# A change to a kernel

A Trainium2 kernel in raw Bass. Each change is traced through the code before it is run; then its result is given, and at the end why.

## The inputs

From the reference program:

~~~python
kernel_name = 'mk_vit_tower_d2_tok_img256_r4_8f6474'
~~~

The reference program's inputs, by name, type and shape:

~~~text
x: float32 [128, 1, 64, 1000]
L0_tok_weight: float32 [1600, 64]
L0_tok_bias: float32 [64]
L0_attn_Wq: float32 [64, 64]
L0_attn_Wk: float32 [64, 64]
L0_attn_Wv: float32 [64, 64]
L0_attn_Wo: float32 [64, 64]
L0_ffn_router_w1: float32 [64, 32]
L0_ffn_router_b1: float32 [32]
L0_ffn_router_w2: float32 [32, 6]
L0_ffn_router_b2: float32 [6]
L0_ffn_expert_w1: float32 [6, 64, 64]
L0_ffn_expert_b1: float32 [6, 64]
L0_ffn_expert_w2: float32 [6, 64, 64]
L0_ffn_expert_b2: float32 [6, 64]
L0_ffn_expert_w3: float32 [6, 64, 64]
L0_ffn_expert_b3: float32 [6, 64]
L1_attn_Wq_comp: float32 [64, 64]
L1_attn_Wkv_comp: float32 [64, 64]
L1_attn_Wqc: float32 [64, 48]
L1_attn_Wqr: float32 [64, 16]
L1_attn_Wkc: float32 [64, 48]
L1_attn_Wkr: float32 [64, 16]
L1_attn_Wv: float32 [64, 64]
L1_ffn_router_w: float32 [8, 64]
L1_ffn_w1: float32 [8, 64, 64]
L1_ffn_b1: float32 [8, 64]
L1_ffn_w2: float32 [8, 64, 64]
L1_ffn_b2: float32 [8, 64]
~~~

## The kernel

This version passes the check below. Parts that the changes do not touch are left out, as marked.

~~~python
from contextlib import ExitStack
import concourse.bass as bass
import numpy as np
from concourse import mybir
F32 = mybir.dt.float32
F32R = mybir.dt.float32r
BF16 = mybir.dt.bfloat16
ALU = mybir.AluOpType
ACT = mybir.ActivationFunctionType
AX_X = mybir.AxisListType.X
B = 128
R = 64
T = 1000
PW, SW = 25, 12
L = (T - PW) // SW + 1
D = 64
G = 8
NG = B // G
NPAIR = G // 2
HALF = NPAIR * L
E0, E1 = 6, 8
EP = 8
RH = 32
ROPE0 = 48
EPS = 1e-5
BIG = 1e30
CP = 32
# ... lines 28 to 34 stand in the diff
def constants():
    l = np.arange(L)
    count = np.maximum(l, 1).astype(np.float32)
    relu_mask = (l[:, None] <= l[None, :]).astype(np.float32) / count[None, :]
    causal_bias = np.where(l[None, :] <= l[:, None], 0.0, -BIG).astype(np.float32)
    half = (D - ROPE0) // 2
    theta = (np.float32(1.0) / np.power(np.float32(10000.0), np.arange(half, dtype=np.float32) / np.float32(half))).astype(np.float32)
    angle = (np.arange(L, dtype=np.float32)[:, None] * theta[None, :]).astype(np.float32)
    cos, sin = np.cos(angle).astype(np.float32), np.sin(angle).astype(np.float32)
    rope_c, rope_s = np.ones((2, D, L), np.float32), np.zeros((2, D, L), np.float32)
    for i in range(half):
        rope_c[:, ROPE0 + 2 * i] = rope_c[:, ROPE0 + 2 * i + 1] = cos[:, i]
        rope_s[:, ROPE0 + 2 * i] = -sin[:, i]
        rope_s[:, ROPE0 + 2 * i + 1] = sin[:, i]
    out = {
        "c_ident": np.eye(128, dtype=np.float32),
        "c_relu_mask": relu_mask,
        "c_causal_bias": causal_bias,
        "c_rope_c": rope_c.reshape(2 * D, L),
        "c_rope_s": rope_s.reshape(2 * D, L),
    }
    for tag, E in (("0", E0), ("1", E1)):
        sel = np.zeros((2, 2, CP, E // 2, 2, D), np.float32)
        part = np.zeros((3, CP, 3), np.float32)
        for i in range(3):
            part[i, :, i] = 1.0
# ... lines 61 to 63 left out
        out["c_part" + tag] = part.reshape(NR, 3)
        out["c_first" + tag] = np.tile((E - np.arange(E)).astype(np.float32), (L, 1))
    return out
def in_groups(step, first=0):
    for g in range(first, NG):
        step(g)
def exists(g):
    return 0 <= g < NG
# ... lines 72 to 74 left out
class Chain:
    def __init__(self, eng, sem):
        self.eng, self.sem, self.k = eng, sem, 0
    def mark(self, ins):
        ins.then_inc(self.sem, 1)
# ... lines 80 to 83 left out
    def __call__(self, ins):
        self.mark(ins)
# ... lines 86 to 88 left out
def slots(t, g):
    return t[:, g * G:g * G + G, :]
def slot(t, g, b):
    return t[:, g * G + b, :]
def column(t, g, b):
    return t[:, g * G + b:g * G + b + 1]
def build(nc, A, out):
    with ExitStack() as ctx:
        def sb(name, shape, dt=F32):
            return ctx.enter_context(nc.sbuf_tensor(name, shape, dt))
        psum = ctx.enter_context(nc.psum_tensor("bank", [128, 8, 512], F32))
        banks = [psum[:, i, :] for i in range(8)]
        h = sb("h", [L, B, D])
        stats = sb("stats", [L, B, 6])
        mean = sb("mean", [L, B])
        rstd = sb("rstd", [L, B])
        tmp = sb("tmp", [L, 3, B])
        centred = sb("centred", [L, G, D])
        ident = sb("ident", [128, 128])
        ident16 = sb("ident16", [128, 128], BF16)
        def sem(name):
            return ctx.enter_context(nc.semaphore(name))
# ... lines 111 to 119 stand in the diff
        stage_rope_attention(nc, banks, h, stats, ident, attn[1], norm[2], norm[3], Z)
        stage_moe(nc, psum, h, stats, ident, ident16, 1, moe[1], norm[3], None, Z, out)
def zeroed_tiles(sb, sem):
    Z = Tiles()
    Z.z = [sb(f"z{p}", [128, NPAIR, 2, L]) for p in (0, 1)]
    Z.v = [sb(f"v{p}", [128, NPAIR * 2 * D]) for p in range(4)]
    Z.pt = [sb(f"pt{p}", [128, G, L]) for p in (0, 1)]
    Z.cp = sb("cp", [L, 2 * G, 3, CP], BF16)
    Z.ct = [sb(f"ct{p}", [128, G, L], BF16) for p in (0, 1)]
# ... lines 129 to 171 stand in the diff
                    W.clear(pool)
                for f in range(AHEAD):
                    following.normalise(pool, f)
            @block.scalar
            def _(act):
                for s in (0, 1):
                    act.dma_start(weight[s * R:(s + 1) * R, :, :], w).then_inc(weights, 16)
                for s in (0, 1):
# ... lines 180 to 195 stand in the diff
                def turn(u):
                    if u == 0:
                        pe.wait_ge(consts, 3 * 16)
                    if u >= 1:
                        pe.wait_ge(stored, u)
                    for s in (0, 1):
                        pe.wait_ge(activated, 2 * u + 1 + s)
# ... lines 203 to 229 stand in the diff
                    if u in MULTIPLY_IN:
                        k = MULTIPLY_IN.index(u)
                        for i in (0, 1):
                            attn[i].multiply(pe, k, banks[6 + i])
# ... lines 234 to 268 stand in the diff
                            attn[i].place(dve, k, banks[6 + i])
                    if u in PREPARE_IN:
# ... lines 271 to 277 stand in the diff
        self.h, self.stats, self.mean, self.rstd, self.tmp, self.centred = shared
        self.xn = xn
        self.delay = delay
        self.own, self.varied = sem(name + "_own"), sem(name + "_varied")
        self.rooted, self.scaled = sem(name + "_rooted"), sem(name + "_scaled")
        self.shifted, self.normed = sem(name + "_shifted"), sem(name + "_normed")
        self.k = 0
    def link(self, dve, ins):
        self.k += 1
        ins.then_inc(self.own, 1)
        dve.wait_ge(self.own, self.k)
    def vary(self, dve, half):
        cols = slice(half * B // 2, (half + 1) * B // 2)
        even, odd = self.stats[:, cols, 1], self.stats[:, cols, 4]
        var, d, q = (self.tmp[:, i, cols] for i in range(3))
        n = D // 2
        self.link(dve, dve.tensor_tensor(d, even, odd, ALU.subtract))
        self.link(dve, dve.scalar_tensor_tensor(var, d, float(n * n) / D / D, d, ALU.mult, ALU.mult))
        self.link(dve, dve.tensor_tensor(q, self.stats[:, cols, 2], self.stats[:, cols, 5], ALU.add))
        self.link(dve, dve.scalar_tensor_tensor(var, q, 1.0 / D, var, ALU.mult, ALU.add))
        dve.tensor_scalar(var, var, EPS, None, ALU.add).then_inc(self.varied, 1)
        self.link(dve, dve.tensor_tensor(d, even, odd, ALU.add))
        self.link(dve, dve.tensor_scalar(self.mean[:, cols], d, 0.5, None, ALU.mult))
    def root(self, act, half):
        cols = slice(half * B // 2, (half + 1) * B // 2)
        act.wait_ge(self.varied, half + 1)
        act.activation(self.rstd[:, cols], self.tmp[:, 0, cols], ACT.Sqrt).then_inc(self.rooted, 1)
    def invert(self, dve, half):
        cols = slice(half * B // 2, (half + 1) * B // 2)
        var, d, q = (self.tmp[:, i, cols] for i in range(3))
        rstd = self.rstd[:, cols]
# ... lines 309 to 311 left out
        self.link(dve, dve.tensor_tensor(q, d, d, ALU.mult))
        self.link(dve, dve.tensor_tensor(q, q, var, ALU.mult))
        self.link(dve, dve.tensor_scalar(q, q, -0.5, 1.5, ALU.mult, ALU.add))
        dve.tensor_tensor(rstd, d, q, ALU.mult).then_inc(self.scaled, 1)
    def rows(self, g):
        return self.xn[g % 3][:].rearrange("p (b d) -> p b d", d=D)
    def normalise(self, pool, g):
        pool.wait_ge(self.scaled, 2 if g >= NG // 2 else 1)
        wait(pool, self.normed, g)
        mean, rstd = (t[:, G * g:G * g + G].unsqueeze(2) for t in (self.mean, self.rstd))
        pool.tensor_tensor(self.centred[:], slots(self.h, g), mean.broadcast_to([L, G, D]), ALU.subtract).then_inc(self.shifted, 1)
        pool.wait_ge(self.shifted, g + 1)
        pool.tensor_tensor(self.rows(g), self.centred[:], rstd.broadcast_to([L, G, D]), ALU.mult).then_inc(self.normed, 1)
    @staticmethod
    def after_dve(dve, g, mine, following):
        if mine is not None and g == 0:
            for b in range(G):
                ins = dve.bn_stats(slot(mine.stats, NG - 1, b), slot(mine.h, NG - 1, b))
            mine.link(dve, ins)
# ... lines 331 to 334 left out
        if following is not None and g == 10:
            if mine is not None:
                dve.wait_ge(mine.normed, NG // 2)
            following.vary(dve, 0)
        if following is not None and g == 12:
            following.invert(dve, 0)
    @staticmethod
    def after_act(act, g, mine, following):
        if mine is not None and g == 1 + mine.delay:
            mine.root(act, 1)
        if following is not None and g == 11:
            following.root(act, 0)
def relu_weights(nc, A, sb, sem, ident):
# ... lines 348 to 353 left out
    loaded, cleared, in_bank, placed = sem("ra_loaded"), sem("ra_cleared"), sem("ra_in_bank"), sem("ra_placed")
# ... lines 355 to 357 left out
    def load(eng):
        for i, n in enumerate(("L0_attn_Wq", "L0_attn_Wk", "L0_attn_Wv", "L0_attn_Wo")):
            eng.dma_start(raw[:, i, :], A[n]).then_inc(loaded, 16)
        eng.dma_start(W.mask[:], A["c_relu_mask"]).then_inc(loaded, 16)
    def multiply(pe, k, bank):
        if k == 0:
            pe.wait_ge(loaded, 5 * 16)
            for s in (0, 1):
                pe.matmul(bank[s * D:(s + 1) * D, s * D:(s + 1) * D], raw[:, 0, :], raw[:, 1, :], start=True, stop=True)
            pe.transpose(bank[0:D, 3 * D:4 * D], raw[:, 3, :], ident[0:D, 0:D]).then_inc(in_bank, 1)
# ... lines 368 to 380 left out
    W.clear, W.load, W.multiply, W.place = clear, load, multiply, place
    return W
def rope_weights(nc, A, sb, sem, ident):
# ... lines 384 to 389 left out
    W.bias = sb("sa_bias", [L, L])
    loaded, cleared, in_bank, placed = sem("sa_loaded"), sem("sa_cleared"), sem("sa_in_bank"), sem("sa_placed")
    def clear(pool):
        pool.memset(W.w[:], 0.0).then_inc(cleared, 1)
    def load(eng):
        for i, n in enumerate(("L1_attn_Wq_comp", "L1_attn_Wkv_comp")):
            eng.dma_start(comp[:, i, :], A[n]).then_inc(loaded, 16)
        for i, n in enumerate(("L1_attn_Wqc", "L1_attn_Wkc")):
            eng.dma_start(heads[:, i, 0:ROPE0], A[n]).then_inc(loaded, 16)
        for i, n in enumerate(("L1_attn_Wqr", "L1_attn_Wkr")):
            eng.dma_start(heads[:, i, ROPE0:D], A[n]).then_inc(loaded, 16)
        eng.dma_start(heads[:, 2, :], A["L1_attn_Wv"]).then_inc(loaded, 16)
        eng.dma_start(W.rope[:, 0, :], A["c_rope_c"]).then_inc(loaded, 16)
        eng.dma_start(W.rope[:, 1, :], A["c_rope_s"]).then_inc(loaded, 16)
        eng.dma_start(W.bias[:], A["c_causal_bias"]).then_inc(loaded, 16)
    def multiply(pe, k, bank):
        if k == 0:
            pe.wait_ge(loaded, 10 * 16)
            for i in (0, 1):
                mm = pe.transpose(bank[0:D, D * i:D * i + D], comp[:, i, :], ident[0:D, 0:D])
# ... lines 410 to 416 left out
    def place(dve, k, bank):
# ... lines 418 to 422 left out
        for s in (0, 1):
            rows, cols = slice(s * D, (s + 1) * D), slice(s * D, (s + 1) * D)
            for i, at in ((0, 0), (1, 1), (2, 4)):
                dve.tensor_copy(W.w[rows, at, cols], bank[rows, D * i:D * i + D])
# ... lines 427 to 429 left out
    W.clear, W.load, W.multiply, W.place = clear, load, multiply, place
    return W
def stage_relu_attention(nc, banks, h, stats, ident, W, mine, following, Z):
    with ExitStack() as ctx:
        def sb(name, shape, dt=F32):
            return ctx.enter_context(nc.sbuf_tensor(name, shape, dt))
        def sem(name):
            return ctx.enter_context(nc.semaphore("ra_" + name))
        xt = [sb(f"ra_xt{p}", [128, HALF]) for p in (0, 1)]
        x_bank, q_bank, v_bank, s_bank, o_bank = banks[0], banks[1], banks[2], banks[3:5], banks[5:7]
# ... lines 440 to 450 left out
        added = sem("added")
        with nc.Block() as block:
            @block.gpsimd
            def _(pool):
# ... lines 455 to 457 left out
                def step(f):
                    wait(pool, x_turned, f - 2)
                    mine.normalise(pool, f)
                in_groups(step, AHEAD)
# ... lines 462 to 468 left out
                for f in range(AHEAD):
                    following.normalise(pool, f)
            @block.scalar
            def _(act):
                def copy_x(g):
                    act.wait_ge(x_turned, g + 1)
                    act.activation(xt[g % 2][:], x_bank[:, 0:HALF], ACT.Copy).then_inc(x_ready, 1)
                def copy_qv(g):
# ... lines 477 to 480 left out
                    for s in (0, 1):
                        rows = slice(s * D, (s + 1) * D)
                        act.activation(qz[g % 2][rows, :, s, :], q_bank[rows, 0:HALF].rearrange("p (j l) -> p j l", l=L), ACT.Copy).then_inc(q_ready, 1)
# ... lines 484 to 487 left out
                    act.activation(v[g % 3][0:L, :], v_bank[0:L, :], ACT.Copy).then_inc(v_ready, 1)
# ... lines 489 to 491 left out
                def step(g):
                    if exists(g + 2):
                        copy_x(g + 2)
                    if exists(g + 1):
                        copy_qv(g + 1)
                    LayerNorm.after_act(act, g, mine, following)
                in_groups(step)
            @block.tensor
            def _(pe):
                def turn(g):
                    pe.wait_ge(normed, g + 1)
                    wait(pe, x_ready, g)
                    for j in range(NPAIR):
                        mm = pe.transpose(x_bank[:, L * j:L * j + L], mine.rows(g)[:, 2 * j:2 * j + 2, :], ident[0:L, 0:L])
                    mm.then_inc(x_turned, 1)
                def project(g):
                    pe.wait_ge(x_ready, g + 1)
                    wait(pe, q_ready, 2 * g)
                    pe.matmul(q_bank[:, 0:HALF], W.qk[:], xt[g % 2][:], start=True, stop=True).then_inc(q_done, 1)
                    wait(pe, v_ready, g)
                    for j in range(NPAIR):
                        mm = pe.matmul(v_bank[0:L, 128 * j:128 * j + 128], xt[g % 2][:, L * j:L * j + L], W.vo[:], start=True, stop=True)
                    mm.then_inc(v_done, 1)
                def mix(g):
                    pe.wait_ge(v_ready, g + 1)
                    pe.wait_ge(weighed, 2 * g + 2)
                    wait(pe, added, g - 1)
# ... lines 519 to 524 left out
                def step(g):
                    pe.wait_ge(q_ready, 2 * g + 2)
                    for c in (0, 1):
                        wait(pe, weighed, 2 * g - 1 + c)
                        for j in (2 * c, 2 * c + 1):
                            mm = pe.matmul(s_bank[c][0:L, (j % 2) * 2 * L:(j % 2 + 1) * 2 * L], xt[g % 2][:, L * j:L * j + L],
                                           qz[g % 2][:, j, :, :], start=True, stop=True)
                        mm.then_inc(scored, 1)
                    if exists(g + 2):
                        turn(g + 2)
                    if exists(g + 1):
                        project(g + 1)
                    if exists(g - 1):
                        mix(g - 1)
                in_groups(step)
                mix(NG - 1)
            @block.vector
            def _(dve):
# ... lines 543 to 545 left out
                def add(g):
                    dve.wait_ge(mixed, g + 1)
                    dve.tensor_tensor(slots(h, g), o_bank[g % 2][0:L, :].rearrange("p (b d) -> p b d", d=D), slots(h, g), ALU.add).then_inc(added, 1)
                def statistics(g):
                    dve.wait_ge(added, g + 1)
                    for b in range(G):
                        dve.bn_stats(slot(stats, g, b), slot(h, g, b))
                def step(g):
                    for c in (0, 1):
                        dve.wait_ge(scored, 2 * g + 1 + c)
                        wait(dve, mixed, g - 1)
                        dve.scalar_tensor_tensor(
                            pt[g % 2][0:L, NPAIR * c:NPAIR * c + NPAIR, :], s_bank[c][0:L, 0:HALF].rearrange("p (b l) -> p b l", l=L), 0.0,
                            W.mask[:].unsqueeze(1).broadcast_to([L, NPAIR, L]), ALU.max, ALU.mult).then_inc(weighed, 1)
                    if exists(g - 2):
                        statistics(g - 2)
                    if exists(g - 1):
                        add(g - 1)
                    LayerNorm.after_dve(dve, g, mine, following)
# ... lines 565 to 567 left out
def stage_rope_attention(nc, banks, h, stats, ident, W, mine, following, Z):
    with ExitStack() as ctx:
        def sb(name, shape, dt=F32):
            return ctx.enter_context(nc.sbuf_tensor(name, shape, dt))
        def sem(name):
            return ctx.enter_context(nc.semaphore("sa_" + name))
        w, rope, bias = W.w, W.rope, W.bias
# ... lines 575 to 608 left out
        shared = sem("shared")
        scaled = sem("scaled")
        added = sem("added")
        SCALE = float(D) ** -0.5
        with nc.Block() as block:
            @block.gpsimd
            def _(pool):
# ... lines 616 to 619 left out
                def rotate(g):
# ... lines 621 to 625 left out
                    pool.tensor_tensor(q[p][:], turn_c[:, 0], turn_s[:, 0], ALU.add).then_inc(rotated, 1)
                    pool.wait_ge(rotated, 3 * g + 1)
                    for s in (0, 1):
                        ins = pool.tensor_tensor(kz[p][s * D:(s + 1) * D, :, s, :], turn_c[s * D:(s + 1) * D, 1],
                                                 turn_s[s * D:(s + 1) * D, 1], ALU.add)
                        ins.then_inc(rotated, 1)
                def step(g):
                    rotate(g)
                    if exists(g + 3):
                        normal(g + 3)
                    else:
                        f = g + 3 - NG
                        pool.wait_ge(rotated, 3 * g + 3)
                        following.normalise(pool, f)
                        pool.wait_ge(following.normed, f + 1)
                in_groups(step)
            @block.scalar
            def _(act):
                def copy_x(g):
                    act.wait_ge(x_turned, g + 1)
                    act.activation(xt[g % 2][:], xo_bank[:, 0:HALF], ACT.Copy).then_inc(x_ready, 1)
                def copy_v(g):
                    act.wait_ge(v_done, g + 1)
                    wait(act, mixed, g - 3)
                    act.activation(v[g % 4][0:L, :], v_bank[0:L, :], ACT.Copy).then_inc(v_ready, 1)
                def copy_p(g):
                    act.wait_ge(p_turned, g + 1)
                    wait(act, mixed, g - 1)
                    for c in (0, 1):
                        act.activation(pt[g % 2][0:L, NPAIR * c:NPAIR * c + NPAIR, :], p_bank[c][0:L, 0:HALF].rearrange("p (b l) -> p b l", l=L),
                                       ACT.Copy).then_inc(p_ready, 1)
                def raise_(g):
                    act.wait_ge(shifted, g + 1)
                    wait(act, p_turned, g - 1)
                    wait(act, shared, g - 1)
# ... lines 661 to 669 left out
                def step(g):
                    if exists(g - 1):
                        copy_p(g - 1)
                    if exists(g + 3):
                        copy_x(g + 3)
                    raise_(g)
                    if exists(g + 2):
                        copy_v(g + 2)
                    LayerNorm.after_act(act, g, mine, following)
# ... lines 679 to 681 left out
            def _(pe):
# ... lines 683 to 735 left out
                def step(g):
                    if exists(g + 1):
                        score(g)
                    if exists(g - 1):
                        turn_p(g - 1)
                    if g == NG - 2:
                        score(NG - 1)
                    if exists(g + 3):
                        turn(g + 3)
                    if exists(g + 2):
                        project(g + 2)
                    if exists(g - 1):
                        mix(g - 1)
                    if exists(g + 2):
                        project_v(g + 2)
# ... lines 751 to 754 left out
            def _(dve):
                def rope_parts(g):
                    dve.wait_ge(qk_done, g + 1)
                    wait(dve, rotated, 3 * g)
                    for i in (0, 1):
                        ins = dve.tensor_tensor(turn_c[:, i], qk_bank[i][:, 0:HALF].rearrange("p (j l) -> p j l", l=L),
                                                rope[:, 0, :].unsqueeze(1).broadcast_to([128, NPAIR, L]), ALU.mult)
                    ins.then_inc(cos_done, 1)
                    dve.wait_ge(sw_done, g + 1)
                    for i in (0, 1):
                        ins = dve.tensor_tensor(turn_s[:, i], sw_bank[i][:, 0:HALF].rearrange("p (j l) -> p j l", l=L),
                                                rope[:, 1, :].unsqueeze(1).broadcast_to([128, NPAIR, L]), ALU.mult)
                    ins.then_inc(sin_done, 1)
                def mask(g):
                    for c in (0, 1):
                        dve.wait_ge(scored, 2 * g + 1 + c)
                        dve.tensor_tensor(masked[g % 2][:, NPAIR * c:NPAIR * c + NPAIR, :], s_bank[c][0:L, 0:HALF].rearrange("p (b l) -> p b l", l=L),
                                          bias[:].unsqueeze(1).broadcast_to([L, NPAIR, L]), ALU.add).then_inc(biased, 1)
# ... lines 773 to 775 left out
                    dve.tensor_scalar(low[g % 2][:], top[:], -SCALE, None, ALU.mult).then_inc(shifted, 1)
                def add(g):
                    dve.wait_ge(raised, G * g + G)
                    dve.reciprocal(share[:], total[g % 2][:]).then_inc(shared, 1)
                    dve.wait_ge(shared, g + 1)
                    dve.wait_ge(mixed, g + 1)
                    dve.tensor_tensor(mixed_sb[:], xo_bank[0:L, :].rearrange("p (b d) -> p b d", d=D),
                                      share[:].unsqueeze(2).broadcast_to([L, G, D]), ALU.mult).then_inc(scaled, 1)
                    dve.wait_ge(scaled, g + 1)
                    dve.tensor_tensor(slots(h, g), mixed_sb[:], slots(h, g), ALU.add).then_inc(added, 1)
                def statistics(g):
                    dve.wait_ge(added, g + 1)
# ... lines 788 to 791 left out
                def step(g):
                    if exists(g + 1):
                        mask(g)
                    if g == NG - 2:
                        mask(NG - 1)
                    if exists(g + 2):
                        rope_parts(g + 2)
                    if exists(g - 2):
                        statistics(g - 2)
                    if exists(g - 1):
                        add(g - 1)
                    LayerNorm.after_dve(dve, g, mine, following)
# ... lines 804 to 806 left out
def moe_weights(nc, A, sb, sem, layer):
    last = layer == 1
    E = E1 if last else E0
# ... lines 810 to 821 left out
    W.part = sb(tag + "part", [NR, 3])
    W.sel_raw = sb(tag + "sel_raw", [128, NP * 128])
    W.sel = sb(tag + "sel", [128, NP * 128], BF16)
    W.first = sb(tag + "first", [L, E])
# ... lines 826 to 830 left out
    W.loaded, W.cleared, W.prepared = sem(tag + "loaded"), sem(tag + "cleared"), sem(tag + "prepared")
# ... lines 832 to 837 left out
    def load(eng):
        def get(dst, src):
            W.n_loads += 1
            eng.dma_start(dst, src).then_inc(W.loaded, 16)
        w_in, b_in = A["L1_ffn_w1" if last else "L0_ffn_expert_w1"], A["L1_ffn_b1" if last else "L0_ffn_expert_b1"]
        w_out, b_out = A["L1_ffn_w2" if last else "L0_ffn_expert_w3"], A["L1_ffn_b2" if last else "L0_ffn_expert_b3"]
        eng.wait_ge(W.cleared, len(zeroed))
        with nc.allow_non_contiguous_dma(reason="small biases"):
            for s in (0, 1):
                get(W.w1[s * D:(s + 1) * D, :, :], w_in.rearrange("e d h -> d e h"))
                get(W.b1[s * D:(s + 1) * D, :], b_in.rearrange("(k e) h -> e h k", e=2)[s])
                get(W.wo[s * D:(s + 1) * D, :, :], w_out.rearrange("(k e) h d -> e h k d", e=2)[s])
            for r in range(3):
                for i in range(3):
                    get(W.bo_raw[r * CP + i * EP:r * CP + i * EP + E, :], b_out)
            get(W.part[:], A[f"c_part{layer}"])
            get(W.sel_raw[:], A[f"c_sel{layer}"])
            get(W.first[:], A[f"c_first{layer}"])
            for s in (0, 1):
                if last:
                    get(W.wr[s * D:(s + 1) * D, s * EP:s * EP + E], A["L1_ffn_router_w"].rearrange("e d -> d e"))
                else:
                    get(W.wr[s * D:(s + 1) * D, s * RH:(s + 1) * RH], A["L0_ffn_router_w1"])
                    get(W.b2[s * D:(s + 1) * D, :], A["L0_ffn_expert_b2"].rearrange("(k e) h -> e h k", e=2)[s])
                    get(W.br1[s * RH:(s + 1) * RH, :], A["L0_ffn_router_b1"].rearrange("(r a) -> r a", a=1))
                    get(W.wr2[s * RH:(s + 1) * RH, s * EP:s * EP + E], A["L0_ffn_router_w2"])
                    get(W.wr2[2 * RH:2 * RH + 1, s * EP:s * EP + E], A["L0_ffn_router_b2"].rearrange("(a e) -> a e", a=1))
            if not last:
                for e in range(E):
                    s = e % 2
                    get(W.w2[s * D:(s + 1) * D, e // 2, s * D:(s + 1) * D], A["L0_ffn_expert_w2"][e])
    def prepare(dve):
        done = 0
        def link(ins):
            nonlocal done
            done += 1
            ins.then_inc(W.prepared, 1)
            dve.wait_ge(W.prepared, done)
        dve.wait_ge(W.loaded, W.n_loads * 16)
        link(dve.tensor_copy(W.sel[:], W.sel_raw[:]))
        for j in range(3):
            src = W.bo_raw if j == 0 else W.bo_rest
# ... lines 880 to 887 left out
    W.clear, W.load, W.prepare = clear, load, prepare
    return W
def stage_moe(nc, psum, h, stats, ident, ident16, layer, W, mine, following, Z, out):
    last = layer == 1
    E = E1 if last else E0
# ... lines 893 to 901 left out
    with ExitStack() as ctx:
        def sb(name, shape, dt=F32):
            return ctx.enter_context(nc.sbuf_tensor(f"m{layer}_{name}", shape, dt))
        def sem(name):
            return ctx.enter_context(nc.semaphore(f"m{layer}_{name}"))
# ... lines 907 to 945 left out
        added = sem("added")
        chain = sem("chain")
        sent = [sem(f"sent{p}") for p in (0, 1)] if last else None
        with nc.Block() as block:
            @block.sync
            def _(sp):
                if last:
                    dst = out.rearrange("b l d -> l b d")
                    def step(g):
                        sp.wait_ge(added, g + 1)
                        sp.dma_start(dst[:, G * g:G * g + G, :], fin[g % 2][:]).then_inc(sent[g % 2], 16)
                    in_groups(step)
                    for p in (0, 1):
                        sp.wait_ge(sent[p], NG // 2 * 16)
            @block.gpsimd
            def _(pool):
                def step(f):
                    wait(pool, x_turned, f - 2)
                    mine.normalise(pool, f)
# ... lines 965 to 970 left out
            def _(act):
                def copy_x(f):
# ... lines 973 to 977 left out
                    act.activation(xt[f % len(xt)][:], front[:, 0:HALF], ACT.Copy).then_inc(x_ready, 1)
                def router_hidden(f):
                    act.wait_ge(r_done, f + 1)
                    wait(act, routed, f)
                    act.activation(rh[0:2 * RH, :], front[0:2 * RH, 0:HALF], ACT.Relu, bias=W.br1[:]).then_inc(r_ready, 1)
# ... lines 983 to 991 left out
                def combine(g):
                    act.wait_ge(c_turned, g + 1)
                    wait(act, o_done, g - 1)
                    act.activation(ct[g % 2][0:NR, :, :], back[0:NR, 0:G * L // 2].bitcast(BF16).rearrange("p (b l) -> p b l", l=L),
                                   ACT.Copy).then_inc(c_ready, 1)
                def hidden1(g, k):
# ... lines 998 to 1000 left out
                    act.activation(h1[n % RING][:], h1_bank, ACT.Gelu if last else ACT.Relu, bias=W.b1[:, k:k + 1]).then_inc(h1_ready, 1)
                def hidden2(g, k):
# ... lines 1003 to 1005 left out
                    act.activation(h2[n % RING][:], h2_bank, ACT.Relu, bias=W.b2[:, k:k + 1]).then_inc(h2_ready, 1)
                def output(g):
                    act.wait_ge(o_done, g + 1)
                    wait(act, o_turned, g)
                    act.activation(osb[:], o_bank[:, 0:HALF], ACT.Copy).then_inc(o_ready, 1)
# ... lines 1011 to 1022 left out
                def step(g):
                    f = g + FRONT
                    for k in range(NP):
                        if k < LAST:
                            hidden1(g, k + 1)
                        elif exists(g + 1):
                            hidden1(g + 1, 0)
                        if k == 0 and exists(f) and not last:
                            copy_x(f)
                        if not last:
                            hidden2(g, k)
                            if k == 0 and exists(f):
                                router_hidden(f)
                            if k == 0 and exists(g - 1):
                                output(g - 1)
                            if (g % 2, k) == (0, 2) and exists(g + 2):
                                exponents(g // 2 + 1)
                        if (g % 2, k) == SECOND and exists(g + 1):
                            weight_of_second(g // 2 + 1)
                        if k == COMBINE and exists(g + 1):
                            combine(g + 1)
                        if k == COMBINE and exists(f + 1) and last:
                            copy_x(f + 1)
                    LayerNorm.after_act(act, g, mine, following)
# ... lines 1047 to 1050 left out
            def _(pe):
# ... lines 1052 to 1060 left out
                def router(f):
                    pe.wait_ge(x_ready, f + 1)
                    pe.matmul(front[0:2 * RH, 0:HALF], W.wr[:], xt[f % len(xt)][:], start=True, stop=True).then_inc(r_done, 1)
# ... lines 1064 to 1072 left out
                def turn_combine(g):
                    pe.wait_ge(cp_ready, g // 2 + 1)
                    if g >= 2:
                        pe.wait_ge(added, g - 1)
# ... lines 1077 to 1115 left out
                def sum_pair(g, k):
# ... lines 1117 to 1119 left out
                    for s in (0, 1):
                        cols = slice(s * D, (s + 1) * D)
# ... lines 1122 to 1128 left out
                def finish_sum(g):
                    for s in (0, 1):
                        cols = slice(s * D, (s + 1) * D)
# ... lines 1132 to 1138 left out
                def turn_output(g):
# ... lines 1140 to 1144 left out
                    if g == NG - 1:
                        pe.wait_ge(added, g)
# ... lines 1147 to 1215 left out
            def _(dve):
# ... lines 1217 to 1220 left out
                def take_logits(f):
# ... lines 1222 to 1228 left out
                    dve.tensor_tensor(here, bank, wide(top[:, f % 2, :], G), ALU.subtract).then_inc(lg_read, 1)
                def route(n, k):
                    src = lg[n % 2] if last else ev
# ... lines 1232 to 1245 left out
                    if k == 1:
# ... lines 1247 to 1250 left out
                        ins = dve.tensor_reduce(second, rest[:], AX_X, ALU.max)
                        if last:
                            ins.then_inc(exp_in, 1)
                            dve.wait_ge(exp_in, n + 1)
                        else:
                            ch(ins)
                            dve.scalar_tensor_tensor(small[:, 3, :], second, -1.0, small[:, 6, :], ALU.add, ALU.mult).then_inc(exp_in, 1)
# ... lines 1258 to 1275 left out
                    if k >= 5:
                        i = k - 5
                        wait(dve, c_turned, 2 * n)
                        at = slice(i * EP, i * EP + E)
                        ins = dve.tensor_copy(cp[:, :, :, at], (cw if i == 0 else rest)[:].unsqueeze(2).broadcast_to([L, 2 * G, 3, E]))
                        if i == 2:
                            ins.then_inc(cp_ready, 1)
# ... lines 1283 to 1285 left out
                def weigh(g, k):
# ... lines 1287 to 1290 left out
                    src = h1 if last else h2
                    dve.tensor_tensor(hm[k][:], cb_bank, src[n % RING][:], ALU.mult).then_inc(hm_ready, 1)
                def output(g):
                    dve.wait_ge(o_done, g + 1)
                    wait(dve, o_turned, g)
                    dve.tensor_tensor(osb[:], o_banks[0], xt[g % len(xt)][:], ALU.add).then_inc(o_even, 1)
                    dve.wait_ge(o_even, g + 1)
                    dve.tensor_tensor(osb[:], o_banks[1], osb[:], ALU.add).then_inc(o_ready, 1)
                def residual(g):
# ... lines 1300 to 1302 left out
                    dst = fin[g % 2][:] if last else slots(h, g)
# ... lines 1304 to 1315 left out
                def step(g):
                    f = g + FRONT
                    n = g // 2 + 1
                    for k in range(NP):
                        if k == 1:
                            if last and exists(g - 1):
                                output(g - 1)
                            if exists(f):
                                take_logits(f)
                        if k == 2 and exists(g - 1):
                            residual(g - 1)
                        if exists(2 * n):
                            for r in ROUTE.get((g % 2, k), ()):
                                route(n, r)
                        if not last and g % 2 == 0 and k < 2 and exists(g - 3 + k):
                            statistics(g - 3 + k)
                        if not last and g == NG - 1 and k == 0:
                            statistics(g - 2)
                        weigh(g, k)
                    LayerNorm.after_dve(dve, g, mine, following)
# ... lines 1336 to 1348 left out
def kernel(**inputs):
# ... lines 1350 to 1352 left out
    arrays, A = {}, {}
    for name in _INS:
        a = np.ascontiguousarray(inputs[name])
        arrays[f"in_{name}_dram"] = a
        A[name] = nc.dram_tensor(f"in_{name}_dram", a.shape, mybir.dt.from_np(a.dtype), kind="ExternalInput").ap()
    for name, a in constants().items():
        arrays[f"{name}_dram"] = np.ascontiguousarray(a)
        A[name] = nc.dram_tensor(f"{name}_dram", a.shape, mybir.dt.from_np(a.dtype), kind="ExternalInput").ap()
# ... lines 1361 to 1364 left out
~~~

## The check

Each version is built for the chip and then run in the instruction-level simulator with its race detector on. The run must end, and the outputs must be finite and agree with the reference within bounds. A version can fail by a data race, a semaphore race, a deadlock, NaN or inf, wrong values, a read of memory that it has not written, or a refusal by the build. The simulator fills memory that was never written with NaN and refuses most reads of bytes that still belong to an earlier tile.

## Change 1, to the kernel above

~~~diff
--- before.py
+++ after.py
@@ -28,7 +28,8 @@
 NR = 3 * CP
 UNIT = 16
 NU = B // UNIT
-NBLOCK = L + (PW - 1) // SW
+HP = L // 2
+SLOTS = 5
 LOAD_IN, MULTIPLY_IN, PREPARE_IN = {0: (0, 1), 1: (2,), 2: (3,)}, (2, 3), (4, 5)
 RING = 3
 AHEAD = 3
@@ -111,9 +112,15 @@
         attn = [relu_weights(nc, A, sb, sem, ident), rope_weights(nc, A, sb, sem, ident)]
         moe = [moe_weights(nc, A, sb, sem, layer) for layer in (0, 1)]
         shared = (h, stats, mean, rstd, tmp, centred)
-        xn = [[sb(f"xn{i}{p}", [L, G * D]) for p in range(3)] for i in (0, 1)]
-        norm = [LayerNorm(sem, f"ln{i}", shared, xn[i % 2], i == 1) for i in range(4)]
-        stage_patches(nc, A, banks, h, stats, ident, ident16, attn, moe, norm[0])
+        def layer_norm(i, xn):
+            return LayerNorm(sem, f"ln{i}", shared, xn, i == 1)
+        def normalised(i):
+            return [sb(f"xn{i}{p}", [L, G * D]) for p in range(3)]
+        xn = [normalised(0)]
+        norm = [layer_norm(0, xn[0])]
+        stage_patches(nc, A, psum, banks, h, stats, ident, ident16, attn, moe, norm[0])
+        xn.append(normalised(1))
+        norm += [layer_norm(i, xn[i % 2]) for i in (1, 2, 3)]
         Z = zeroed_tiles(sb, sem)
         stage_relu_attention(nc, banks, h, stats, ident, attn[0], norm[0], norm[1], Z)
         stage_moe(nc, psum, h, stats, ident, ident16, 0, moe[0], norm[1], norm[2], Z, None)
@@ -129,43 +136,53 @@
     Z.rh = sb("rh", [2 * RH + 1, HALF])
     Z.pool_cleared, Z.dve_cleared = sem("z_pool_cleared"), sem("z_dve_cleared")
     return Z
-def stage_patches(nc, A, banks, h, stats, ident, ident16, attn, moe, following):
+def stage_patches(nc, A, psum, banks, h, stats, ident, ident16, attn, moe, following):
     with ExitStack() as ctx:
         def sb(name, shape, dt=F32):
             return ctx.enter_context(nc.sbuf_tensor(name, shape, dt))
         def sem(name):
             return ctx.enter_context(nc.semaphore(name))
         x = A["x"].rearrange("(k s) o r t -> (s o r) k t", s=2)
-        image = [sb(f"image{p}", [128, NPAIR, T]) for p in range(3)]
-        cols = [sb(f"cols{p}", [128, SW, UNIT // 2, NBLOCK]) for p in (0, 1)]
+        image = [sb(f"image{p}", [128, 2, T]) for p in range(SLOTS)]
+        fore = [sb(f"fore{p}", [128, SW, UNIT // 2, HP]) for p in (0, 1)]
+        mid = [sb(f"mid{p}", [128, SW, UNIT // 2, HP]) for p in (0, 1)]
+        aft = sb("aft", [128, SW, UNIT // 2, HP])
+        ends = [sb(f"ends{p}", [128, 2, UNIT // 2, HP]) for p in (0, 1)]
         weight = sb("tok_weight", [128, PW, D])
+        w_sum = sb("tok_weight_sum", [128, SW, D])
         bias = sb("tok_bias", [128, 1])
+        both = sb("tok_both", [128, 2, NPAIR * HP])
         fm = [[sb(f"tok_fm{p}{s}", [128, HALF]) for s in (0, 1)] for p in (0, 1)]
-        loaded = [[sem(f"image_loaded{p}{q}") for q in (0, 1)] for p in range(3)]
+        loaded = [sem(f"image_loaded{p}") for p in range(SLOTS)]
         weights, consts = sem("weights_loaded"), sem("consts_loaded")
-        parted = sem("image_parted")
+        copied, parted, behind = sem("image_copied"), sem("image_parted"), sem("image_behind")
+        weighted = sem("weights_summed")
         summed = sem("patches_summed")
+        shared = sem("patches_shared")
+        added = sem("patches_added")
         activated = sem("patches_activated")
         turned = sem("patches_turned")
         stored = sem("patches_stored")
         own = sem("patches_own")
-        sum_bank = [banks[0:2], banks[2:4]]
         turn_bank = banks[4:6]
         w = A["L0_tok_weight"].rearrange("(r c) d -> r c d", c=PW)
         b1 = A["L0_tok_bias"].rearrange("(d a) -> d a", a=1)
+        def blocks(pairs, n):
+            first = (0, 0, SW, 2 * SW - 8)[n]
+            at = n * SW - first
+            return pairs[:, :, first:first + 2 * SW * HP].rearrange("p k (m c) -> p c k m", c=2 * SW)[:, at:at + (SW if n < 3 else 1)]
+        def sums(u):
+            return psum[:, 2 * (u % 2):2 * (u % 2) + 2, 0:3 * HALF // 2]
+        def parts(u, s):
+            return sums(u)[:, s, :].rearrange("p (a m) -> p a m", a=3)[:, 0:3:2, :]
         with nc.Block() as block:
             @block.sync
             def _(sp):
-                def load(g):
-                    for q in (0, 1):
-                        sp.dma_start(image[g % 3][:, 2 * q:2 * q + 2, :], x[:, NPAIR * g + 2 * q:NPAIR * g + 2 * q + 2, :]).then_inc(loaded[g % 3][q], 16)
-                for g in range(3):
-                    load(g)
-                def step(g):
-                    if exists(g + 3):
-                        sp.wait_ge(parted, 2 * g + 2)
-                        load(g + 3)
-                in_groups(step)
+                for i in range(4 * NU):
+                    if i >= SLOTS:
+                        sp.wait_ge(behind, i - SLOTS + 1)
+                        sp.wait_ge(copied, i - SLOTS + 1)
+                    sp.dma_start(image[i % SLOTS][:], x[:, 2 * i:2 * i + 2, :]).then_inc(loaded[i % SLOTS], 16)
             @block.gpsimd
             def _(pool):
                 for W in (*attn, *moe):
@@ -180,16 +197,41 @@
                     act.dma_start(bias[s * D:(s + 1) * D, :], b1).then_inc(consts, 16)
                 act.dma_start(ident[:], A["c_ident"]).then_inc(consts, 16)
                 act.wait_ge(consts, 3 * 16)
+                def store(u):
+                    act.wait_ge(turned, u + 1)
+                    for s in (0, 1):
+                        ins = act.activation(h[:, UNIT * u + s:UNIT * u + UNIT:2, :], turn_bank[s][0:L, :].rearrange("p (b d) -> p b d", d=D), ACT.Copy)
+                    ins.then_inc(stored, 1)
+                def copy(u, q):
+                    i, k = 4 * u + q, 2 * q
+                    act.wait_ge(loaded[i % SLOTS], i // SLOTS * 16 + 16)
+                    if u >= 2:
+                        act.wait_ge(summed, u - 1)
+                    src = image[i % SLOTS][:]
+                    act.activation(mid[u % 2][:, :, k:k + 2, :], blocks(src, 1), ACT.Copy)
+                    for a in (0, 1):
+                        ins = act.activation(ends[u % 2][:, a, k:k + 2, :], blocks(src, 2 + a)[:, 0], ACT.Copy)
+                    ins.then_inc(copied, 1)
+                for q in range(4):
+                    copy(0, q)
                 for u in range(NU):
+                    if u + 1 < NU:
+                        for q in range(4):
+                            copy(u + 1, q)
                     act.wait_ge(summed, u + 1)
-                    if u >= 2:
-                        act.wait_ge(turned, u - 1)
+                    if u >= 1:
+                        act.wait_ge(added, 2 * u)
+                    act.activation(both[:], sums(u)[:, :, HALF // 2:HALF], ACT.Copy).then_inc(shared, 1)
                     for s in (0, 1):
-                        act.activation(fm[u % 2][s][:], sum_bank[u % 2][s][:, 0:HALF], ACT.Gelu, bias=bias[:]).then_inc(activated, 1)
+                        act.wait_ge(added, 2 * u + 1 + s)
+                        act.activation(fm[u % 2][s][:], fm[u % 2][s][:], ACT.Gelu, bias=bias[:]).then_inc(activated, 1)
+                    if u >= 1:
+                        store(u - 1)
                     for W in LOAD_IN.get(u, ()):
                         (*attn, *moe)[W].load(act)
                     for g in (2 * u, 2 * u + 1):
                         LayerNorm.after_act(act, g, None, following)
+                store(NU - 1)
             @block.tensor
             def _(pe):
                 pe.wait_ge(weights, 2 * 16)
@@ -203,27 +245,31 @@
                         for j in range(NPAIR):
                             mm = pe.transpose(turn_bank[s][0:L, 128 * j:128 * j + 128], fm[u % 2][s][:, L * j:L * j + L], ident[:])
                     mm.then_inc(turned, 1)
-                def window(u, c, s, t, j0, j1):
-                    m = c // SW
-                    return pe.matmul(sum_bank[u % 2][s][t * D:(t + 1) * D, L * j0:L * j1], weight[s * R:(s + 1) * R, c, :],
-                                     cols[u % 2][s * R:(s + 1) * R, c % SW, 2 * j0 + t:2 * j1:2, m:m + L],
-                                     start=(c == 0), stop=(c == PW - 1))
+                def products(u, at, weights, tile, n, more):
+                    for c in range(n):
+                        for s in (0, 1):
+                            for t in (0, 1):
+                                pe.matmul(sums(u)[t * D:(t + 1) * D, s, HALF // 2 * at:HALF // 2 * (at + 1)], weights[s * R:(s + 1) * R, c, :],
+                                          tile[s * R:(s + 1) * R, c, t:UNIT // 2:2, :], start=(c == 0), stop=(c == n - 1 and not more))
+                def last_column(u, at, a):
+                    for s in (0, 1):
+                        for t in (0, 1):
+                            mm = pe.matmul(sums(u)[t * D:(t + 1) * D, s, HALF // 2 * at:HALF // 2 * (at + 1)], weight[s * R:(s + 1) * R, PW - 1, :],
+                                           ends[u % 2][s * R:(s + 1) * R, a, t:UNIT // 2:2, :], start=False, stop=True)
+                    return mm
                 for u in range(NU):
+                    if u >= 2:
+                        pe.wait_ge(added, 2 * u - 2)
                     if u == 0:
-                        for j in (0, 2):
-                            pe.wait_ge(parted, j + 2)
-                            for c in range(PW):
-                                for s in (0, 1):
-                                    for t in (0, 1):
-                                        mm = window(u, c, s, t, j, j + 2)
-                    else:
-                        pe.wait_ge(parted, 4 * u + 4)
-                        if u >= 2:
-                            pe.wait_ge(activated, 2 * u - 2)
-                        for c in range(PW):
-                            for s in (0, 1):
-                                for t in (0, 1):
-                                    mm = window(u, c, s, t, 0, NPAIR)
+                        pe.wait_ge(weighted, 2)
+                    pe.wait_ge(copied, 4 * u + 4)
+                    products(u, 1, w_sum, mid[u % 2], SW, False)
+                    pe.wait_ge(parted, 4 * u + 4)
+                    products(u, 0, weight[:, 0:SW, :], fore[u % 2], SW, True)
+                    last_column(u, 0, 0)
+                    pe.wait_ge(behind, 4 * u + 4)
+                    products(u, 2, weight[:, SW:2 * SW, :], aft, SW, True)
+                    mm = last_column(u, 2, 1)
                     mm.then_inc(summed, 1)
                     if u >= 1:
                         turn(u - 1)
@@ -234,35 +280,51 @@
                 turn(NU - 1)
             @block.vector
             def _(dve):
-                def part(g, q):
-                    u, k = g // 2, NPAIR * (g % 2) + 2 * q
-                    dve.wait_ge(loaded[g % 3][q], g // 3 * 16 + 16)
+                def part(u, q):
+                    i, k = 4 * u + q, 2 * q
+                    dve.wait_ge(loaded[i % SLOTS], i // SLOTS * 16 + 16)
                     if u >= 2:
                         dve.wait_ge(summed, u - 1)
-                    src, dst = image[g % 3][:, 2 * q:2 * q + 2, :], cols[u % 2][:, :, k:k + 2, :]
-                    dve.tensor_copy(dst[:, :, :, 0:NBLOCK - 1], src[:, :, 0:(NBLOCK - 1) * SW].rearrange("p k (m c) -> p c k m", c=SW))
-                    dve.tensor_copy(dst[:, 0, :, NBLOCK - 1:NBLOCK], src[:, :, (NBLOCK - 1) * SW:(NBLOCK - 1) * SW + 1]).then_inc(parted, 1)
-                def store(u):
-                    dve.wait_ge(turned, u + 1)
+                    src = image[i % SLOTS][:]
+                    dve.tensor_tensor(fore[u % 2][:, :, k:k + 2, :], blocks(src, 0), blocks(src, 1), ALU.subtract).then_inc(parted, 1)
+                def part_behind(u, q):
+                    i, k = 4 * u + q, 2 * q
+                    if u >= 1:
+                        dve.wait_ge(summed, u)
+                    src = image[i % SLOTS][:]
+                    dve.tensor_tensor(aft[:, :, k:k + 2, :], blocks(src, 1), blocks(src, 2), ALU.subtract).then_inc(behind, 1)
+                def add(u):
+                    dve.wait_ge(shared, u + 1)
+                    if u >= 2:
+                        dve.wait_ge(turned, u - 1)
                     for s in (0, 1):
-                        ins = dve.tensor_copy(h[:, UNIT * u + s:UNIT * u + UNIT:2, :], turn_bank[s][0:L, :].rearrange("p (b d) -> p b d", d=D))
-                    ins.then_inc(stored, 1)
+                        dve.tensor_tensor(fm[u % 2][s][:].rearrange("p (m a) -> p a m", a=2), parts(u, s),
+                                          both[:, s, :].unsqueeze(1).broadcast_to([128, 2, NPAIR * HP]), ALU.add).then_inc(added, 1)
                 def statistics(g):
                     dve.wait_ge(stored, g // 2 + 1)
                     for b in range(G):
                         dve.bn_stats(slot(stats, g, b), slot(h, g, b))
-                for i in range(4):
-                    part(i // 2, i % 2)
+                for q in range(4):
+                    part(0, q)
+                    part_behind(0, q)
+                    if q == 0:
+                        dve.wait_ge(weights, 2 * 16)
+                        dve.tensor_tensor(w_sum[:], weight[:, 0:SW, :], weight[:, SW:2 * SW, :], ALU.add).then_inc(weighted, 1)
+                        dve.wait_ge(weighted, 1)
+                        dve.tensor_scalar(weight[:, SW:2 * SW, :], weight[:, SW:2 * SW, :], -1.0, None, ALU.mult).then_inc(weighted, 1)
                 dve.wait_ge(consts, 3 * 16)
                 dve.tensor_copy(ident16[:], ident[:]).then_inc(own, 1)
                 for u in range(NU):
                     if u + 1 < NU:
-                        for i in range(4):
-                            part(2 * u + 2 + i // 2, i % 2)
+                        for q in range(4):
+                            part(u + 1, q)
                     if u >= 1:
-                        store(u - 1)
                         statistics(2 * u - 2)
                         statistics(2 * u - 1)
+                    if u + 1 < NU:
+                        for q in range(4):
+                            part_behind(u + 1, q)
+                    add(u)
                     if u in MULTIPLY_IN:
                         k = MULTIPLY_IN.index(u)
                         for i in (0, 1):
@@ -271,7 +333,6 @@
                         moe[PREPARE_IN.index(u)].prepare(dve)
                     for g in (2 * u, 2 * u + 1):
                         LayerNorm.after_dve(dve, g, None, following)
-                store(NU - 1)
                 statistics(NG - 2)
 class LayerNorm:
     def __init__(self, sem, name, shared, xn, delay):
~~~

### Trace

1. Diff by hunk.
- Constants: `NBLOCK` goes; `HP = L // 2` and `SLOTS = 5` arrive.
- `build`: `xn1*` and norms 1 to 3 are created after the patch stage, which now also receives `psum`.
- Tiles: five two-pair images; `fore`, `mid`, `aft` and `ends` replace `cols`; `tok_weight_sum` and `tok_both` are new.
- Semaphores: `copied`, `behind`, `weighted`, `shared`, `added` are new; `loaded` is one per slot.
- Sync: 32 loads gated on `behind` and `copied`.
- Scalar: gains `copy`, the `both` read and `store`.
- Tensor: three product groups per bank.
- Vector: gains subtractions, the weight sum and negation, and `add`; loses `store`.

2. Arithmetic. L = (1000-25)//12+1 = 82, HP = 41, HALF = 328, NU = 8. With e, o, e' as consecutive 12-sample blocks, the even output is W0·e + W1·o + w24·x[24m+24], and the odd one is W0·o + W1·e' + w24·x[24m+36]. The group at=1 gives (W0+W1)·o, at=0 gives W0(e-o), and at=2 gives -W1(o-e'). The sums match.
In `blocks`, n=2 slices 12:996 at offset 12, so x[24+24m]. For n=3 the slice is 16:1000 at offset 20, so x[36+24m], with a last index of 996. Both lie within the 1000 samples.

3. Do the outputs land in the right columns? A product covers 4·41 = 164 columns, and 3·164 = 492 fits a 512-word bank. `fm` is viewed as `"p (m a) -> p a m"`, so column 2(41j+m)+a = 82j+2m+a, which is pair j, row l. The pattern `t:UNIT // 2:2` maps image pair 2j+t to partition half t. `h[:, UNIT * u + s:UNIT * u + UNIT:2, :]` then receives batch 16u+4j+2t+s, in agreement with the view of `x`.

4. Do the three groups in one bank damage each other through cleared bits? Order on the tensor queue is at=1 whole, then at=0 with its last column, then at=2 with its last column. The Trainium skill's PSUM page states that `first_mm` clears bits and not data over bank × quadrants written. Each group is complete before the next one starts there, so the finished sums stay. Row half s writes only bank s of the pair, so different row tiles do not share a bank.

5. Operands. `add` takes one input from PSUM (`parts`) and one from SBUF (`both`), which satisfies the one-PSUM-input limit. The subtractions use three free dimensions, [12, 2, 41]. `copy` and `both` are scalar copies with fp32 outputs in SBUF.

6. Space in bytes. New patch tiles: images 40000, fore and mid 62976, aft 15744, ends 5248, sum 3072, both 1312, together 128352. The old images and `cols` were 48000+64512 = 112512. Deferring `xn1` returns 6144, so growth is 9696. Shared tiles (41216), `xn0` (6144), `tok_weight` (6400) and `fm` (5248) bring the stage to about 187400 without the attention and expert weights. Several of those allocations are left out, so the total cannot be formed. At some 22 to 23 KB for them, the total would be under but near about 208 KiB. No refusal can be concluded.

7. Image slots. Load i into slot i%5 waits for `behind` and `copied` at i-4, which mark image i-5 as finished by `part_behind` and `copy`. Its `fore` read is earlier on the strictly FIFO vector queue. Can the load ring stall `part(u+1, q)`? Image 4u+4+q needs `behind` ≥ 4u+q, so at most image 4u+2 of unit u, processed in an earlier vector trip. The ring does not block.

8. Weights. The sum finishes (`weighted` 1) before the in-place negation, and the tensor engine waits for 2 before its first product. `weight[:, PW-1]` is column 24, outside the negated range 12:24.

9. First trip, u=0. Vector: parts of unit 0 and weights, then `part(1, q)` for images 4 to 7, then `part_behind(1, q)` after `summed` ≥ 1, then `add(0)` after `shared` ≥ 1. Scalar: `copy(0)`, `copy(1)`, `summed` ≥ 1, `both` (shared=1), then `added` ≥ 1 and ≥ 2 with the two Gelus (activated=2). There is no `store`, since `if u >= 1` is false. Everything here can proceed, ending with added=2.

10. Tensor, u=1: inputs are present once `part_behind(1, 3)` is done, so summed=2. `turn(0)` waits for `activated` 1 and 2, both reached, and raises `turned` to 1, subject to the partly omitted body. Nothing is stuck on this engine yet.

11. Second trip, u=1. Who raises `stored` to 1, and when? Vector order in the loop: `part(2, q)`, whose wait `summed` ≥ 1 is met, then `statistics(0)`, which begins `dve.wait_ge(stored, g // 2 + 1)`, i.e. `stored` ≥ 1. Only after both `statistics` calls come `part_behind(2, q)` and `add(1)`.
`stored` is incremented only in the scalar function `store`. Scalar order at u=1: `copy(2)`, `summed` ≥ 2, `added` ≥ 2 (met), `both` (shared=2), then `act.wait_ge(added, 2 * u + 1 + s)` with value 3. Only after those two Gelus does `if u >= 1: store(u - 1)` run.
`added` stands at 2 and reaches 3 only through `add(1)`, which is queued behind `statistics(0)`.

12. Is there a way out of that cycle? Vector waits for `stored` ≥ 1 from `store(0)`; scalar must first pass `added` ≥ 3 from `add(1)`; `add(1)` is behind the vector wait. Both waits are on in-order queues, and no other printed line increments either semaphore. In the old code `store(u - 1)` ran on the vector engine immediately before `statistics`, so the wait could be met; moving it to the scalar engine after the Gelus of unit u closes the loop. Timing plays no part.

13. Remaining places, briefly. `both` is rewritten only after `added` ≥ 2u; the unit 2 sums reuse banks 0 and 1 after `added` ≥ 2; `aft` is rewritten after `summed` ≥ u. No race shows up before the stall. `xn1` takes space only after the patch Block closes, and `norm[0]` needs only `xn0`.

14. Ranking. The wait cycle between `statistics(0)` and the scalar wait for `added` ≥ 3 is met in the second unit on every schedule. Space is the only earlier risk, and it is unproven. The forecast is a deadlock in the patch stage.

Verdict before the run: it deadlocks (chance of passing: 3 in 100).

### Result

The version deadlocked.

~~~text
DeadlockException: Deadlock detected!
simulate(): machine quiescent with 58 timeline(s) still parked — deadlock:
  core 0 I-160: parked on SemWait { wait: SyncWait { sync_type: semaphore, id: 117, ant_name: Some("ln0_scaled"), wait_mode: sem_ge_imm, wait_value: Some(1), wait_reg: None }, receive_overhead_ns: 35 }
  core 0 I-1892: parked on SemWait { wait: SyncWait { sync_type: semaphore, id: 136, ant_name: Some("patches_stored"), wait_mode: sem_ge_imm, wait_value: Some(1), wait_reg: None }, receive_overhead_ns: 7 }
[cut]
~~~

## Trying a fix

Steps 11 and 12 found this cycle: `patches_stored`, wait value 1, is `statistics(0)`; the `ln0_scaled` wait of 1 is `normalise`, downstream. The message is cut before any `added` wait. A repair must store unit u-1 before scalar waits for `add(u)`; no other printed pair repeats the inversion.

~~~diff
--- before.py
+++ after.py
@@ -223,9 +223,9 @@
                         act.wait_ge(added, 2 * u)
                     act.activation(both[:], sums(u)[:, :, HALF // 2:HALF], ACT.Copy).then_inc(shared, 1)
+                    if u >= 1:
+                        store(u - 1)
                     for s in (0, 1):
                         act.wait_ge(added, 2 * u + 1 + s)
                         act.activation(fm[u % 2][s][:], fm[u % 2][s][:], ACT.Gelu, bias=bias[:]).then_inc(activated, 1)
-                    if u >= 1:
-                        store(u - 1)
                     for W in LOAD_IN.get(u, ()):
                         (*attn, *moe)[W].load(act)
~~~

In trip u, `store(u - 1)` needs `turned` at u. That turn follows the products of u, whose inputs the previous vector and scalar trips supply, and needs `activated` only up to 2u. So `stored` reaches u, both statistics run, and `add(u)` releases the Gelus. No tile or semaphore count changes. The remaining risk is a race or wrong value hidden by the early stall; the slot, bank and `fm` waits recount cleanly. Chance of passing: 88 in 100.

The patched version passed the check.

The run confirms the swap: the check passes, so the cycle is gone and no second fault showed behind it; the patched version was not run on a chip. It cures the fault and keeps all of the change. What it gives up is that the Gelus of unit u now stand behind `act.wait_ge(turned, u + 1)` for unit u-1. On reading, issuing `add(u)` before the two `statistics` calls on the vector queue would also break the cycle; that was not run. So the sentence above that a repair must store unit u-1 before scalar waits for `add(u)` is too strict: that order is one repair, not the only one.

## Why change 1 failed

The deciding rule comes from the code: each engine meets its waits in program order, so an increment queued behind a wait cannot release work on which that wait itself depends. Before the change, `store(u - 1)` ran on the vector engine directly before `statistics`, ahead of its wait on the same queue. The Trainium skill calls the scalar and vector queues strict FIFO, so a chip would hang as well.

The trace in hindsight. The forecast was right, and steps 11 and 12 decided it. The recounts agree: 128352 bytes of new patch tiles, growth of 9696, and `behind` ≥ 4u+q for image 4u+4+q.

Step 6 left space open because allocations are left out; the program was built and simulated, so it fits. Step 10 is wrong to call the body of `turn` partly omitted: its waits stand in the kernel, and its transposes and its increment of `turned` stand in the diff. The values that step 10 gives for `activated` and `turned` hold, and the cycle does not need them. The patched version keeps the tiles, products and load ring of steps 2 to 8, and the check accepts them there.

To carry over. When a step such as `store` moves to another engine, list the waits now ahead of its increment on the new queue, and check that none depends on work queued behind the consumer's wait for that increment.
